# Conditioned transformer layer: causal attention, then a routed expert feed-forward network

A Trainium2 kernel in raw Bass, and a series of changes to it. Each change is traced through the code, then its result is given.

The kernel covers 4 batches and 16 heads as 64 attention units, then a feed-forward stage with eight routed experts. A Python list of events, `plan`, sets the schedule, and each engine's block walks it and issues its own part of each event. Most matrix products use three float32r matmuls on high and low halves of the operands. The events named in `MISC` share PSUM banks: the tensor engine counts finished products on `mf`, the scalar engine counts high-half copies on `mh`, and evacuations are counted on `me`. Waits on these counts and on dedicated semaphores such as `s_S`, `s_E` and `s_xg` order the reuse of banks and SBUF buffers.

## The inputs

The reference program's inputs, by name, type and shape:

~~~text
L0_attn_x: float32 [4, 512, 256]
L0_attn_W_K: float32 [16, 128, 256]
L0_attn_W_Q: float32 [16, 128, 256]
L0_attn_W_V: float32 [16, 128, 256]
L0_attn_W_O: float32 [256, 2048]
L0_ffn_down_w: float32 [256, 128]
L0_ffn_down_b: float32 [128]
L0_ffn_up_w: float32 [128, 256]
L0_ffn_up_b: float32 [256]
L0_ffn_router_w: float32 [256, 8]
L0_ffn_router_b: float32 [8]
L0_ffn_shared_w1: float32 [128, 128]
L0_ffn_shared_b1: float32 [128]
L0_ffn_shared_w2: float32 [128, 128]
L0_ffn_shared_b2: float32 [128]
L0_ffn_core_w: float32 [256, 256]
L0_ffn_core_b: float32 [256]
L0_ffn_e0_w1: float32 [128, 128]
L0_ffn_e0_b1: float32 [128]
L0_ffn_e0_w2: float32 [128, 128]
L0_ffn_e0_b2: float32 [128]
L0_ffn_e1_w1: float32 [128, 256]
L0_ffn_e1_b1: float32 [256]
L0_ffn_e1_w2: float32 [256, 128]
L0_ffn_e1_b2: float32 [128]
L0_ffn_e2_w1: float32 [128, 384]
L0_ffn_e2_b1: float32 [384]
L0_ffn_e2_w2: float32 [384, 128]
L0_ffn_e2_b2: float32 [128]
L0_ffn_e3_w1: float32 [128, 512]
L0_ffn_e3_b1: float32 [512]
L0_ffn_e3_w2: float32 [512, 128]
L0_ffn_e3_b2: float32 [128]
L0_ffn_e4_w1: float32 [128, 128]
L0_ffn_e4_b1: float32 [128]
L0_ffn_e4_w2: float32 [128, 128]
L0_ffn_e4_b2: float32 [128]
L0_ffn_e5_w1: float32 [128, 256]
L0_ffn_e5_b1: float32 [256]
L0_ffn_e5_w2: float32 [256, 128]
L0_ffn_e5_b2: float32 [128]
L0_ffn_e6_w1: float32 [128, 384]
L0_ffn_e6_b1: float32 [384]
L0_ffn_e6_w2: float32 [384, 128]
L0_ffn_e6_b2: float32 [128]
L0_ffn_e7_w1: float32 [128, 512]
L0_ffn_e7_b1: float32 [512]
L0_ffn_e7_w2: float32 [512, 128]
L0_ffn_e7_b2: float32 [128]
L0_c: float32 [4, 256]
L0_wmod: float32 [256, 1536]
~~~

## The kernel

This version passes the check below. Parts that the changes do not touch are left out, as marked.

~~~python
from contextlib import ExitStack
import concourse.bass as bass
from concourse import mybir
F32 = mybir.dt.float32
F32R = mybir.dt.float32r
U32 = mybir.dt.uint32
ALU = mybir.AluOpType
ACT = mybir.ActivationFunctionType
AX = mybir.AxisListType
B, S, D, H, DH = 4, 512, 256, 16, 128
NU = B * H
NG = 4
HID = [128, 256, 384, 512, 128, 256, 384, 512]
NC = sum(HID) // 128
ORDER = [3, 2, 0, 1, 4, 5, 6, 7]
PLACE = [n for n, e in enumerate(ORDER) for _ in range(HID[e] // 128)]
LAG = 4
FIRST_ACC = 6
EULER = 2.718281828459045
WARM = 60, 16, 12
INV = 1.0 / float(DH) ** 0.5
BIG = 3.0e38
F_W1, F_DOWN, F_CORE, F_SH1, F_SH2, F_UP, F_RT = 0, 2560, 2816, 3328, 3456, 3584, 3840
F_END = 3856
W2_END = NC * 128
C_ID, C_MASK, C_EXM, C_IOTA, C_COST, C_RB, C_ONE, C_END = 0, 128, 640, 800, 808, 816, 824, 832
B_DOWN, B_SH1, B_B1, B_SH2, B_END = 0, 1, 2, 22, 23
P_OFF = [0, 128, 384, 768]
S_AT = [(1, 0), (2, 256), (1, 128), (0, 0)]
S_ORDER = [(1, [0, 2]), (0, [3]), (2, [1])]
T_BLK = [(0, 4), (4, 3), (8, 2), (7, 1)]
def unit(u):
    return u // 16, (u % 16) // 4, u % 4
def attention_plan():
    pre, post = {}, {}
    fill = {}
    def put(where, i, *events):
        where.setdefault(i, []).extend(events)
    put(post, 0, ("ms",))
    for b in (1, 2, 3):
        i = (0, 2, 5)[b - 1]
        if b == 1:
            put(pre, i, ("h", b, 0))
            put(post, i, ("h", b, 1))
            continue
        fill[i] = [[("st", b, 0)], [("st", b, 1)], [("st", b, 2)], [("st", b, 3)]]
        fill[i + 1] = [[("nm", b, 0)], [("nm", b, 1)]]
        put(post, i + 1, ("h", b, 0))
        put(post, i + 2, ("h", b, 1))
    for n in range(4, 16):
        put(pre, 16 * (n // 4 - 1) + 5 + 2 * (n % 4), ("wh", n))
    for n in range(16, 20):
        put(pre, 34 + n, ("wh", n))
    for b in range(2):
        fill[54 + 4 * b] = [[("st", B + b, k)] for k in range(4)]
        fill[55 + 4 * b] = [[("nm", B + b, 0)], [("nm", B + b, 1)]]
        put(post, 55 + 4 * b, ("h2", b, 0))
        put(post, 56 + 4 * b, ("h2", b, 1))
    put(post, 60, ("wh", 20))
    plan = [("mod0",)] + [("st", 0, k) for k in range(4)] + [
        ("silu",), ("nb", 0), ("nm", 0, 0), ("nm", 0, 1), ("mod",), ("wh", 0), ("ld", 2),
        ("h", 0, 0), ("h", 0, 1), ("wh", 1), ("ld", 3),
        ("q", 0), ("st", 1, 0), ("st", 1, 1), ("k", 0), ("wh", 2), ("ld", 4), ("S", 0), ("st", 1, 2), ("st", 1, 3),
        ("q", 1), ("ri", 0), ("k", 1), ("norm", 0), ("nb", 1), ("ty", 0), ("nm", 1, 0), ("nm", 1, 1), ("v", 0, 0),
        ("mg",), ("tr", 0), ("S", 1), ("q", 2), ("ri", 1), ("k", 2), ("norm", 1), ("ty", 1), ("pt", 0), ("mh",), ("v", 0, 1),
        ("wh", 3), ("tr", 1)]
    loads = {0: [5]}
    for i, events in pre.items():
        for ev in events:
            if ev[0] == "wh":
                loads.setdefault(i + 1, []).append(ev[1] + 2)
    for i in range(NU - 3):
        steps = list(fill.get(i, []))
        def add(*events):
            for ev in events:
                plan.append(ev)
                if steps and ev[0] in ("S", "q", "wo", "z", "v"):
                    plan.extend(steps.pop(0))
        add(("S", i + 2), ("q", i + 3), ("ri", i + 2), ("k", i + 3), ("norm", i + 2))
        if i >= 2:
            add(("wo", i // 2 - 1, i % 2))
        add(("ty", i + 2), ("v", i // 2 + 1, i % 2), ("pt", i + 1))
        add(*pre.get(i, []))
        add(("z", i), ("tr", i + 2))
# ... lines 85 to 88 left out
    plan += [("S", u), ("wo", u // 2 - 2, 1), ("v", u // 2, 1), ("ex", u), ("ri", u), ("r", 0), ("rs", 0, 1),
             ("rs", 0, 2), ("pt", u - 1), ("ra",), ("wx", u // 2 - 2, 1), ("b1",)] + [("rs", 0, k) for k in range(3, 10)] + [
             ("dn", 0), ("z", u - 2)]
    return plan + [("norm", u), ("ty", u), ("tr", u), ("z", u - 1), ("ld", 22)]
def ffn_plan():
    last = NU // 2 - 1
    at = {}
    def put(t, j, *events):
        at.setdefault((t, j), []).extend(events)
    def router(b, steps, weights):
        first, exps, rest = steps
        put(*first, ("r", b))
        put(first[0], first[1] + 1, ("rs", b, 1), ("rs", b, 2))
        for c in range(4):
            put(exps[0], exps[1] + c, ("rp", b, c))
        for k, j in enumerate(rest[1], 3):
            put(rest[0], j, ("rs", b, k))
        put(*weights, ("wt", b))
    put(0, 0, ("rs", 0, 10), ("rs", 0, 11), ("rs", 0, 12))
    put(0, 1, ("wo", last - 1, 0), ("rs", 0, 13), ("rs", 0, 14))
    put(0, 2, ("wo", last - 1, 1), ("wh", 21))
    put(0, 3, ("pt", NU - 1), ("wt", 0), ("wl", 0), ("wl", 1), ("wl", 2))
    put(0, 4, ("wh", 22))
    router(1, ((0, 5), (0, 7), (0, (11, 11, 11, 12, 12, 14, 14, 16, 16, 16, 17, 17))), (0, 19))
    put(0, 6, ("z", NU - 1))
    put(0, 7, ("st", 6, 0), ("st", 6, 1))
    put(0, 8, ("wo", last, 0), ("st", 6, 2), ("st", 6, 3))
    put(0, 9, ("wo", last, 1), ("wl", 3), ("nb", 6))
    put(0, 10, ("nm", 6, 0))
    put(0, 11, ("nm", 6, 1), ("d0", 0))
    put(0, 12, ("d0", 1))
    put(0, 13, ("dn", 1))
    put(0, 14, ("h2", 2, 0), ("d0", 2))
    put(0, 15, ("h2", 2, 1), ("st", 7, 0))
    put(0, 16, ("st", 7, 1), ("st", 7, 2))
    put(0, 17, ("st", 7, 3), ("dta", 0))
    put(0, 18, ("nb", 7), ("dta", 1))
    put(0, 19, ("nm", 7, 0), ("dta", 2))
    put(0, 20, ("nm", 7, 1))
    put(1, 0, ("dt",))
    put(1, 3, ("h2", 3, 0))
    put(1, 4, ("h2", 3, 1), ("D", 0))
    put(1, 5, ("hs", 0, 0))
    put(1, 7, ("gx", 0, 0), ("hs", 0, 1))
    put(1, 9, ("gx", 0, 1))
    late = 14, 14, 14, 15, 15, 16, 16, 18, 18, 18, 19, 19
    router(2, ((1, 5), (1, 8), (1, late)), (2, 0))
    router(3, ((2, 4), (2, 5), (2, late)), (3, 0))
    for t in range(1, B):
        first = t == 1
        put(t, 0, ("xb", t - 1))
        put(t, 3, ("D", t))
        put(t, 6, ("o", t - 1))
        put(t, 11 if first else 7, ("up", t - 1, 0))
        put(t, 12 if first else 8, ("up", t - 1, 1))
        put(t, 12 if first else 9, ("hs", t, 0))
        put(t, 14 if first else 11, ("gx", t, 0), ("hs", t, 1))
        put(t, 17 if first else 14, ("gx", t, 1))
        if t + 1 < B:
            put(t, 17, ("dn", t + 1))
    put(B - 1, 16, ("xb", B - 1))
    chunks = B * (NC + 1)
    plan, later = [], []
    for n in range(chunks + LAG + 1):
        m = n - LAG
        if 0 <= m < chunks and EXP_OF(m) != EXP_OF(m + 1) and EXP_OF(m) != (0, 1) or m == FIRST_ACC:
            t, e = EXP_OF(m) if m != FIRST_ACC else (0, 1)
            plan.append(("acc", t, e))
            if e and 8 * t + e + 3 < 8 * B:
                later.append(8 * t + e + 3)
        while later and ("wt", later[0] // 8) in plan and ("wl", 3) in plan:
            plan.append(("wl", later.pop(0)))
        if n < chunks:
            plan.append(("w1", n))
        if LAG <= n < chunks + LAG:
            plan.append(("w2", m))
# ... lines 165 to 167 left out
def EXP_OF(n):
    t, j = divmod(n, NC + 1)
    return t, (0 if j == 0 else 1 + PLACE[j - 1])
MISC = {"h": True, "q": True, "k": True, "v": True, "z": True, "wo": False, "h2": True, "r": False,
        "dn": True, "up": False, "wt": False, "D": False, "mg": False, "ms": False, "dt": False}
BY_V = (0, 1, 21, 22)
ACT_NM = ((0, 1), (1, 0), (1, 1), (6, 0), (6, 1), (7, 0), (7, 1))
NB_AT = {0: 1, 1: 2, 6: 3, 7: 4}
OWN = [("acc", B - 1, 8)]
def build(nc, x, ct, wmod, wat, wfa, wfb, cst, bcol, b2, ub, cb, out, scr, scw):
# ... lines 178 to 196 left out
    with ExitStack() as ctx:
        def sb(name, cols, dt=F32, parts=128):
            return ctx.enter_context(nc.sbuf_tensor(name, [parts, cols], dt))
        def sem(name):
            return ctx.enter_context(nc.semaphore(name))
        hh, hl = sb("hh", 4096, F32R), sb("hl", 4096, F32R)
        W = [sb("W0", 8192, F32R), sb("W1", 8192, F32R)]
        X = sb("X", 4096)
# ... lines 205 to 228 left out
        with ExitStack() as att:
            def sa(name, cols, dt=F32):
                return att.enter_context(nc.sbuf_tensor(name, [128, cols], dt))
            qk = sa("qk", 2048, F32R)
            PB = sa("PB", 1280)
# ... lines 234 to 246 left out
        PS = [ctx.enter_context(nc.psum_tensor(f"S{n}", [128, 512], F32)) for n in range(3)]
        PT = [ctx.enter_context(nc.psum_tensor(f"T{n}", [128, 512], F32)) for n in range(2)]
        M = [ctx.enter_context(nc.psum_tensor(f"M{n}", [128, 512], F32)) for n in range(3)]
        HID_AT = PS + M[2:]
# ... lines 251 to 277 left out
        s_fin, s_out = sem("s_fin"), sem("s_out")
        def bank(ev):
            return (M + PT)[bank_no[ev]]
        def hi_done(eng, n):
            eng.wait_ge(s_w1, 1) if n == 1 else eng.wait_ge(s_wh, n + (n == 0))
        def lo_done(eng, n):
            if n in BY_V:
                eng.wait_ge(s_wd, 1 + BY_V.index(n))
            else:
                eng.wait_ge(s_wl, n - 1)
        def hT(b, k):
            s = slice(b * 1024 + k * 512, b * 1024 + k * 512 + 512)
            return hh[:, s], hl[:, s]
        def hTc(b, k, c):
            s = slice(b * 1024 + k * 512 + c * 128, b * 1024 + k * 512 + c * 128 + 128)
            return hh[:, s], hl[:, s]
        def wt(slot, at, n):
            return W[slot][:, at:at + n], W[slot][:, 4096 + at:4096 + at + n]
        def z_half(u, c2):
            e = u % 2
            return 2 * e + c2 if u // 2 % 2 == 0 else e + 2 * c2
        def zs(u):
            if u == NU - 2:
                both = ur[:, 1024:2048].rearrange("p (s a n) -> p s a n", s=2, a=2)
                return both[:, :, 0], both[:, :, 1]
            n, m = z_half(u, 0), z_half(u, 1)
            both = zt[:].rearrange("p (s a n) -> p s a n", s=4, a=2)[:, n:m + 1:m - n]
            return both[:, :, 0], both[:, :, 1]
        def zc(u, c2, c):
            if u == NU - 2:
                o = 1024 + c2 * 512 + 128 * c
                return ur[:, o:o + 128], ur[:, o + 256:o + 384]
            o = z_half(u, c2) * 512 + 128 * c
            return zt[:, o:o + 128], zt[:, o + 256:o + 384]
        def P_blocks(i, j0, n):
            a = P_OFF[i] + 128 * j0
            return PB[:, a:a + 128 * n].rearrange("p (j s c) -> p j c s", s=32, c=4)
        def Y_blocks(k, n):
            return Yt.rearrange("p (c k r) -> p k c r", c=4, k=10)[:, k:k + 3 * n - 2:3]
        def pt_block(t, j):
            k, n = T_BLK[j]
            return t[:].rearrange("p (b k r) -> p k b r", b=4, k=10)[:, k:k + n]
        def u_at(t):
            o = (t % 2) * 1024
            return ur[:, o:o + 512], ur[:, o + 512:o + 1024]
        def gx_at(t, k):
            o = (t % 2) * 1024 + k * 512
            return gxh[:, o:o + 512], gxl[:, o:o + 512]
        def acc_at(t):
            return stage[:, 1024 + (t % 2) * 512:1536 + (t % 2) * 512]
        def Gs(n):
            k = (n + 2) % 5
            if k == 4:
                return G4h[:], G4l[:]
            return Gr[:, k * 1024:k * 1024 + 512], Gr[:, k * 1024 + 512:k * 1024 + 1024]
        def wb_at(i):
            o = (i % 4 > 1) * 512
            return (gab if i % 4 in (0, 3) else tmp)[:, o:o + 512]
        def wT(t):
            return rows_r[0:96, (t % 2) * 512:512 + (t % 2) * 512]
        def wF(t):
            return fb[0:8, 0:512]
        def xn_at(ev):
            return stage[:, 0:1024] if ev[:2] in (("h2", 2), ("h2", 3)) else tmp[:]
        def lane(pair, a, n):
            return pair[0][:, a:a + n], pair[1][:, a:a + n]
        def piece(n):
            if n < 16:
                return wat[n // 4][:, (n % 4) * 1024:(n % 4) * 1024 + 1024], (n // 4) % 2, (n % 4) * 1024, 1024
            if n < 20:
                a = (n - 16) * 1024
                w = min(1024, F_END - a)
                return wfa[:, a:a + w], 0, a, w
            a = (n - 20) * 1024
            w = min(1024, W2_END - a)
            return wfb[:, a:a + w], 1, a, w
        def piece_after(n):
            if n < 8:
                return None
            if n < 20:
                return ("wo", 8 * (n // 4) - 9, 1)
            return (("q", NU - 1), ("k", NU - 1), ("v", NU // 2 - 1, 1))[n - 20]
# ... lines 360 to 362 left out
        def _(sp):
            def load(n):
                src, _, _, w = piece(n)
                sp.dma_start(stage[:, (n % 2) * 1024:(n % 2) * 1024 + w], src).then_inc(s_st[n % 2], 16)
            def load_x(b):
                sp.dma_start(X[:, b * 1024:b * 1024 + 1024], x[:, b * 1024:b * 1024 + 1024]).then_inc(s_x[b], 16)
# ... lines 369 to 377 left out
            for ev in plan:
# ... lines 379 to 390 left out
                elif ev[0] == "wl":
                    i = ev[1]
                    sp.wait_ge(s_ws[i // 8], 16)
                    if i in (0, 3):
                        sp.wait_ge(me, use[("wo", NU // 2 - 5 + 4 * (i == 3), 1)] + 1)
                    elif i < 3:
                        sp.wait_ge(mf, use[("h2", 1, 1)] + 1)
                    else:
                        sp.wait_ge(s_ac, acc_no[divmod(i - 4, 8)[0], (i - 4) % 8 + 1] + 1)
# ... lines 400 to 409 left out
                elif ev == ("z", NU - 1):
                    sp.wait_ge(s_gd, 32)
                    sp.wait_ge(s_pt[1], 64 * (NU // 2))
                    flat = scr[1].rearrange("(o b) n -> o (b n)", o=1)
                    sp.dma_start(gab[:, 1024:2048], flat.broadcast_to([128, 1024])).then_inc(s_gb, 16)
# ... lines 415 to 421 left out
        def _(pool):
# ... lines 423 to 431 left out
            for ev in plan:
# ... lines 433 to 438 left out
                if ev[0] == "mg":
# ... lines 440 to 450 left out
                    for n in range(2):
                        pool.dma_start(scr[n], fb[0:4, 256 * n:256 * n + 256]).then_inc(s_gd, 16)
                if ev[0] == "mh":
                    pool.wait_ge(s_gd, 32)
# ... lines 455 to 470 left out
                if ev == ("wh", 1):
                    _, slot, a, w = piece(1)
                    pool.wait_ge(s_st[1], 16)
                    pool.tensor_copy(wt(slot, a, w)[0], stage[:, 1024:2048]).then_inc(s_w1, 1)
                if ev[0] == "wh" and ev[1] not in BY_V:
                    n = ev[1]
# ... lines 477 to 481 left out
                if ev[0] == "wx" or ev[0] == "wo" and ("wx",) + ev[1:] not in plan:
                    _, p, c2 = ev
                    a = unit(2 * p)[1] * 1024 + c2 * 512
                    pool.wait_ge(me, use[("wo", p, c2)] + 1)
                    if p:
                        pool.wait_ge(s_y, 2 * p + c2 - 1)
# ... lines 488 to 496 left out
                if ev[0] == "hs":
                    _, t, k = ev
                    pool.wait_ge(me, use[("h2", t, 1)] + 1)
                    pool.wait_ge(mf, use[("h2", 3, 1)] + 1)
                    a, l = hT(t, k)
                    pool.wait_ge(s_xg, 2 * t + k)
# ... lines 503 to 515 left out
                if ev[0] == "up" and ev[1] < B - 1:
# ... lines 517 to 519 left out
                    pool.wait_ge(me, use[ev] + 1)
                    pool.tensor_tensor(y, y, fb[:, c * 512:c * 512 + 512], ALU.add).then_inc(s_fin, 1)
        @block.scalar
        def _(act):
            act.dma_start(sil[:, 0:8], ct).then_inc(s_ct, 16)
            def exps(u, ns):
                for n in ns:
                    bk, chunks = S_ORDER[n]
                    act.wait_ge(s_M, 3 * u + n + 1)
                    if u > 0 and n == 0:
                        act.wait_ge(s_ty, u)
                    for i in chunks:
                        w = 128 * (i + 1)
                        a = S_AT[i][1]
                        ins = act.activation(PB[:, P_OFF[i]:P_OFF[i] + w], PS[bk][:, a:a + w], ACT.Exp,
                                             bias=nb[:, i:i + 1], scale=-1.0, accum_out=sm[:, i:i + 1])
                    ins.then_inc(s_E, 1)
            for ev in plan:
                kind = ev[0]
                if kind == "mod0":
                    act.wait_ge(s_ct, 16)
                    act.activation(sil[:, 8:16], sil[:, 0:8], ACT.Exp, scale=-1.0).then_inc(s_sil, 1)
                elif kind == "b1":
                    act.wait_ge(s_bc, 16)
                    act.activation(g0[:, 0:20], bc[:, B_B1:B_B1 + 20], ACT.Gelu).then_inc(s_g0, 1)
                elif kind == "wh" and ev[1] != 1:
                    n = ev[1]
                    _, slot, a, w = piece(n)
                    act.wait_ge(s_st[n % 2], 16 * (n // 2 + 1))
                    if piece_after(n):
                        act.wait_ge(mf, use[piece_after(n)] + 1)
                    act.copy(wt(slot, a, w)[0], stage[:, (n % 2) * 1024:(n % 2) * 1024 + w]).then_inc(s_wh, 1)
                elif kind == "nm" and ev[1:] in ACT_NM:
                    _, n, k = ev
                    b = n % B
                    dst = stage if n >= 6 else tmp
                    act.wait_ge(s_nb, NB_AT[n])
                    if n == 6:
                        act.wait_ge(s_wd, 1 + BY_V.index(22))
                    elif n and k == 0:
                        act.wait_ge(mf, tmp_read[n - 1])
                    for c in (2 * k, 2 * k + 1):
                        s = slice(b * 1024 + 256 * c, b * 1024 + 256 * c + 256)
                        ins = act.activation(dst[:, 256 * c:256 * c + 256], X[:, s], ACT.Identity,
                                             bias=rs[:, 8 + c:9 + c], scale=rs[:, 4 + c:5 + c])
                    ins.then_inc(s_xn, 1)
                elif kind in ("h", "h2"):
                    _, b, k = ev
                    o = 0 if kind == "h" else 16
                    act.wait_ge(mf, use[ev] + 1)
                    if use[ev] == 0:
                        act.wait_ge(s_mc, 1)
                    bias = modt[:, o + 4 * k + b:o + 4 * k + b + 1]
                    scale = modt[:, o + 8 + 4 * k + b:o + 9 + 4 * k + b]
                    act.activation(hT(b, k)[0], bank(ev)[:], ACT.Identity, bias=bias, scale=scale).then_inc(mh, 1)
                    act.activation(bank(ev)[:], bank(ev)[:], ACT.Identity, bias=bias, scale=scale).then_inc(s_v, 1)
                elif kind == "norm":
                    u = ev[1]
                    act.wait_ge(s_ri, u + 1)
                    for i in (1, 0, 2, 3):
                        p = PB[:, P_OFF[i]:P_OFF[i] + 128 * (i + 1)]
                        act.activation(p, p, ACT.Copy, scale=ri[:, i:i + 1]).then_inc(s_P3, 1)
                elif kind in ("q", "k", "v", "z"):
                    act.wait_ge(mf, use[ev] + 1)
                    if kind == "q":
                        dst = qk[:, 0:512]
                    elif kind == "k":
                        dst = qk[:, 1024:1536]
                    elif kind == "v":
                        o = (ev[1] % 2) * 1024 + ev[2] * 512
                        dst = vh[:, o:o + 512]
                    else:
                        dst = zs(ev[1])[0]
                    src = bank(ev)[:].rearrange("p (s n) -> p s n", s=2) if kind == "z" else bank(ev)[:]
                    act.copy(dst, src).then_inc(mh, 1)
                    if kind == "q" and ev[1] >= 2:
                        exps(ev[1] - 1, [1, 2])
                elif kind == "ex" or kind == "S" and ev[1] < NU - 1:
                    u = ev[1]
                    exps(u, [0] if 1 <= u < NU - 1 else [0, 1, 2])
                elif kind == "ra":
                    act.wait_ge(s_rt, 3)
                    act.activation(rt[:, 64:96], rt[:, 32:64], ACT.Exp).then_inc(s_ra, 1)
                elif kind == "pt":
                    u = ev[1]
                    act.wait_ge(s_pt[u % 2], 64 * (u // 2 + 1))
                    for c in range(2):
                        s = slice(640 * c, 640 * c + 640)
                        act.copy(pth[u % 2][:, s], ptl[u % 2][:, s].bitcast(F32)).then_inc(s_ph, 1)
                elif kind == "dn":
                    t = ev[1]
                    act.wait_ge(mf, use[ev] + 1)
                    if t:
                        act.wait_ge(me, use[("dn", t - 1)] + 1)
                    act.activation(u_at(t)[0], bank(ev)[:], ACT.Gelu,
                                   bias=bc[:, B_DOWN:B_DOWN + 1]).then_inc(mh, 1)
                    act.activation(bank(ev)[:], bank(ev)[:], ACT.Gelu,
                                   bias=bc[:, B_DOWN:B_DOWN + 1]).then_inc(s_v, 1)
                elif kind == "gx":
                    _, t, k = ev
                    act.wait_ge(s_xl, 2 * t + k)
                    if t >= 2:
                        act.wait_ge(mf, use[("up", t - 2, 1)] + 1)
                    act.wait_ge(s_hs, 2 * t + k + 1)
                    act.activation(stage[:, 512:1024], stage[:, 0:512], ACT.Gelu).then_inc(s_v, 1)
                    act.activation(gx_at(t, k)[0], stage[:, 0:512], ACT.Gelu).then_inc(s_xg, 1)
                elif kind == "w1":
# ... lines 627 to 629 left out
                    if n == 3:
                        act.wait_ge(s_ty, NU)
                    act.wait_ge(s_f1, n + 1)
                    act.activation(Gs(n)[0], HID_AT[n % 4][:], ACT.Gelu, bias=bias).then_inc(s_gh, 1)
                    act.activation(HID_AT[n % 4][:], HID_AT[n % 4][:], ACT.Gelu, bias=bias).then_inc(s_v, 1)
        @block.tensor
        def _(pe):
            def mm3(o, lhs, rhs, start, stop, **kw):
                pe.matmul(o, lhs[0], rhs[0], start=start, stop=False, **kw)
                pe.matmul(o, lhs[0], rhs[1], start=False, stop=False, **kw)
                return pe.matmul(o, lhs[1], rhs[0], start=False, stop=stop, **kw)
            pe.wait_ge(s_z, 1)
            def warm(n):
                for _ in range(n):
                    pe.matmul(PT[0][:, 0:128], Dz[:], Dz[:], start=True, stop=True)
            warm(WARM[0])
            ln_no = 0
            for ev in plan:
                kind = ev[0]
                if kind in MISC:
                    m = use[ev]
                    o = bank(ev)
                    if used_before[ev] and kind != "dt":
                        pe.wait_ge(me, use[used_before[ev]] + 1)
                if kind == "mod":
                    pe.wait_ge(s_wm, 16)
                    pe.wait_ge(s_sil, 2)
                    wm = PB[:, 0:1024].rearrange("p (k n) -> p k n", k=2)
                    sl = sil[:, 16:24].rearrange("p (k n) -> p k n", k=2)
                    for n in range(4):
                        for k in range(2):
                            ins = pe.matmul(PS[0][:, 4 * n:4 * n + 4], wm[:, k, 128 * n:128 * n + 128], sl[:, k, :],
                                            start=(k == 0), stop=(k == 1))
                    ins.then_inc(s_mod, 1)
                    warm(WARM[1])
                elif kind == "mg":
                    pe.wait_ge(s_wm2, 16)
# ... lines 667 to 710 left out
                elif kind == "S":
# ... lines 712 to 717 left out
                    for n, (bk, chunks) in enumerate(S_ORDER):
                        if u > 0:
                            pe.wait_ge(s_E, 3 * u - 3 + n + 1)
                        for i in chunks:
                            a, w = S_AT[i][1], 128 * (i + 1)
                            ins = mm3(PS[bk][:, a:a + w], lane(q, 128 * i, 128), lane(kk, 0, w), True, True)
                        ins.then_inc(s_S, 1)
                elif kind == "z":
                    u = ev[1]
# ... lines 727 to 731 left out
                    else:
                        pe.wait_ge(s_pl, 2 * u + 2 - 2 * (u > NU - 2))
                    for j in range(4):
                        ins = mm3(o[:, 128 * j:512], (vh[:, va + 256 * j:va + 256 * j + 128],
# ... lines 736 to 749 left out
                elif kind == "r":
                    b = ev[1]
                    lo_done(pe, 19)
                    pe.wait_ge(me, use[("h2", b, 1)] + 1)
                    both = W[0][:].rearrange("p (a n) -> p a n", a=2)
                    for c in range(4):
# ... lines 756 to 761 left out
                elif kind == "dn":
                    t = ev[1]
                    lo_done(pe, 19)
                    pe.wait_ge(me, use[("h2", t, 1)] + 1)
                    for k in range(2):
                        ins = mm3(o[:], wt(0, F_DOWN + 128 * k, 128), hT(t, k), k == 0, k == 1)
                    ins.then_inc(mf, 1)
                elif kind == "w1":
                    n = ev[1]
                    t, j = divmod(n, NC + 1)
                    if j == 0:
                        pe.wait_ge(me, use[("dn", t)] + 1)
                    if n >= 4:
                        pe.wait_ge(s_gl, n - 3)
                    elif n == 3:
                        pe.wait_ge(me, use[last_of[2]] + 1)
                    else:
                        pe.wait_ge(s_E, 3 * NU)
                    a = F_SH1 if j == 0 else F_W1 + 128 * (j - 1)
                    mm3(HID_AT[n % 4][:], wt(0, a, 128), u_at(t), True, True).then_inc(s_f1, 1)
                elif kind == "w2":
                    n = ev[1]
                    t, j = divmod(n, NC + 1)
                    X_ = acc_no[EXP_OF(n)]
# ... lines 786 to 795 left out
                elif kind == "dta":
                    o = bank(("dt",))
                    if ev[1] == 0:
                        lo_done(pe, 22)
                        pe.wait_ge(s_gz, 1)
                        pe.wait_ge(me, use[used_before[("dt",)]] + 1)
                    for c in range(7 * ev[1], min(NC, 7 * ev[1] + 7)):
                        both = W[1][:].rearrange("p (a n) -> p a n", a=2)[:, :, 128 * c:128 * c + 128]
# ... lines 804 to 817 left out
                elif kind == "D":
                    t = ev[1]
                    pe.wait_ge(me, use[("wt", t)] + 1)
                    pe.wait_ge(me, use[("dt",)] + 1)
                    pe.matmul(o[:], Dm[:], wT(t), start=True, stop=True).then_inc(mf, 1)
                elif kind == "ug":
                    _, t, c2 = ev
                    o = bank(("up", t, c2))
                    pe.wait_ge(me, use[used_before[("up", t, c2)]] + 1)
                    pe.wait_ge(s_xl, 2 * t + 2)
                    for c in range(2):
# ... lines 829 to 844 left out
        def _(v):
            chain = [0]
            s_l = ctx.enter_context(nc.semaphore("s_l"))
            def link(ins):
                chain[0] += 1
                ins.then_inc(s_l, 1)
                v.wait_ge(s_l, chain[0])
            def bcast(ap, shape):
                return ap.broadcast_to(shape)
            def per(ap):
                return bcast(ap.rearrange("p (a n) -> p a n", n=1), [128, 4, 8])
            def router(ev, b, k):
                L, e0, pr = rt[:, 0:32], rt[:, 32:64], rt[:, 64:96]
                L3, e3, pr3 = (a.rearrange("p (a n) -> p a n", a=4) for a in (L, e0, pr))
                mx = rt[:, 96:100]
                ee, ga_, gb_ = rt[:, 168:172], rt[:, 172:176], rt[:, 176:180]
                rb, co, io = (cc[:, a:a + 8].rearrange("p (a n) -> p a n", a=1) for a in (C_RB, C_COST, C_IOTA))
                io4 = bcast(io, [128, 4, 8])
                top = [rt[:, 128 + 8 * c:136 + 8 * c] for c in range(4)]
                if k == 0:
                    v.wait_ge(mf, use[ev] + 1)
                    if b:
                        v.wait_ge(s_rt, 15 * b)
                    o = bank(ev)[:, 0:64].rearrange("p (a n) -> p a n", a=4)
                    link(v.tensor_tensor(L3, o[:, :, 0:8], bcast(rb, [128, 4, 8]), ALU.add))
                    v.tensor_tensor(L3, L3, o[:, :, 8:16], ALU.add).then_inc(me, 1)
                    v.wait_ge(me, use[ev] + 1)
                    return v.tensor_tensor(L3, L3, bcast(co, [128, 4, 8]), ALU.subtract)
                if k == 1:
                    return v.tensor_reduce(mx, L3, AX.X, ALU.max)
                if k == 2:
                    return v.tensor_tensor(e3, L3, per(mx), ALU.subtract)
                if k == 3:
                    v.wait_ge(s_le, 5 * b) if b else v.wait_ge(s_ra, 1)
                    return v.tensor_reduce(mx, pr3, AX.X, ALU.add)
                if k == 4:
                    return v.reciprocal(mx, mx)
                if k == 5:
                    return v.tensor_tensor(pr3, pr3, per(mx), ALU.mult)
                if k == 6:
                    for c in range(4):
                        ins = v.max(top[c], pr[:, 8 * c:8 * c + 8])
                    return ins
                if k == 7:
                    for c in range(4):
                        ins = v.max_index(ru[:, 8 * c:8 * c + 8], top[c], pr[:, 8 * c:8 * c + 8])
                    return ins
                if k == 8:
                    return v.tensor_copy(L, ru[:])
                if k == 9:
                    return v.tensor_tensor(rt[:, 160:164], rt[:, 129:160:8], rt[:, 128:160:8], ALU.subtract)
                if k == 10:
                    v.wait_ge(s_le, 5 * b + 1)
                    return v.tensor_scalar(ga_, ee, 1.0, None, ALU.add)
                if k == 11:
                    return v.reciprocal(ga_, ga_)
                if k == 12:
                    v.tensor_tensor(e3, io4, per(L[:, 0:32:8]), ALU.is_equal)
                    v.tensor_tensor(pr3, io4, per(L[:, 1:32:8]), ALU.is_equal)
                    return v.tensor_tensor(gb_, ga_, ee, ALU.mult)
                if k == 13:
                    v.tensor_tensor(e3, e3, per(ga_), ALU.mult)
                    return v.tensor_tensor(pr3, pr3, per(gb_), ALU.mult)
                w = wg[:, 32 * b:32 * b + 32]
                link(v.tensor_tensor(w.rearrange("p (a n) -> p a n", a=4), e3, pr3, ALU.add))
                w4 = w.rearrange("p (c a n) -> p c a n", c=4, a=1)
                o4 = wgw[:, 0:384].rearrange("p (c a n) -> p c a n", c=4, a=3)
                if b:
                    v.wait_ge(mf, use[("wt", b - 1)] + 1)
                link(v.tensor_copy(o4[:, :, 0:2, 0:8], w4.broadcast_to([128, 4, 2, 8])))
                return v.tensor_tensor(o4[:, :, 2:3, 0:8], w4, o4[:, :, 0:1, 0:8].bitcast(F32), ALU.subtract)
            def silu():
                v.wait_ge(s_ct, 16)
                v.wait_ge(s_sil, 1)
                link(v.tensor_scalar(sil[:, 16:24], sil[:, 8:16], 1.0, None, ALU.add))
                link(v.reciprocal(sil[:, 16:24], sil[:, 16:24]))
                v.tensor_tensor(sil[:, 16:24], sil[:, 16:24], sil[:, 0:8], ALU.mult).then_inc(s_sil, 1)
            xv = 0
            for ev in plan:
                kind = ev[0]
                if kind == "mod0":
                    v.memset(Dz[:], 0).then_inc(s_z, 1)
                elif kind == "mod":
                    v.wait_ge(s_mod, 1)
                    v.tensor_copy(modt[:, 0:8], PS[0][:, 0:8])
                    v.tensor_scalar(modt[:, 8:16], PS[0][:, 8:16], 1.0, None, ALU.add).then_inc(s_mc, 1)
                elif kind == "mg":
                    v.wait_ge(s_b, 48)
                    v.wait_ge(s_bc, 16)
                    v.tensor_tensor(oub[:], oub[:], gab[:, 0:256], ALU.add).then_inc(s_ob, 1)
                    v.tensor_scalar(bc[:, B_SH2:B_SH2 + 1], bc[:, B_SH2:B_SH2 + 1], 0.1, None, ALU.mult).then_inc(s_ob, 1)
                    v.wait_ge(mf, use[ev] + 1)
                    v.tensor_copy(fb[0:4, 0:512], bank(ev)[0:4, :]).then_inc(me, 1)
                elif kind == "ms":
                    v.wait_ge(mf, use[ev] + 1)
                    v.tensor_copy(modt[:, 16:24], bank(ev)[:, 0:8])
                    v.tensor_scalar(modt[:, 24:32], bank(ev)[:, 8:16], 1.0, None, ALU.add).then_inc(me, 1)
                elif kind == "wh" and ev[1] in BY_V:
                    n = ev[1]
                    _, slot, a, w = piece(n)
                    hi, lo = wt(slot, a, w)
                    hi_done(v, n)
                    v.tensor_tensor(lo, stage[:, (n % 2) * 1024:(n % 2) * 1024 + w], hi.bitcast(F32), ALU.subtract)\
                     .then_inc(s_wd, 1)
                elif kind == "silu":
                    silu()
                elif kind == "st":
                    _, n, k = ev
                    b = n % B
# ... lines 954 to 991 left out
                elif kind in ("h", "h2"):
                    _, b, k = ev
                    hi, lo = hT(b, k)
                    xv += 1
                    v.wait_ge(mh, rd[ev] + 1)
                    v.wait_ge(s_v, xv)
                    v.tensor_tensor(lo, bank(ev)[:], hi.bitcast(F32), ALU.subtract).then_inc(me, 1)
                elif kind in ("q", "k", "v", "z"):
                    v.wait_ge(mh, rd[ev] + 1)
                    if kind == "q":
                        hi, lo = qk[:, 0:512], qk[:, 512:1024]
# ... lines 1003 to 1012 left out
                elif kind == "S":
# ... lines 1014 to 1018 left out
                    for n, (bk, chunks) in enumerate(S_ORDER):
                        v.wait_ge(s_S, 3 * u + n + 1)
                        for i in chunks:
                            a, w = S_AT[i][1], 128 * (i + 1)
# ... lines 1023 to 1026 left out
                elif kind == "ri":
                    u = ev[1]
                    v.wait_ge(s_E, 3 * u + 3)
                    if u:
                        v.wait_ge(s_P3, 4 * u)
                    v.reciprocal(ri[:], sm[:]).then_inc(s_ri, 1)
                elif kind == "ty":
                    u = ev[1]
# ... lines 1035 to 1042 left out
                elif ev == ("pt", NU - 2):
                    for c in range(2):
                        s = slice(640 * c, 640 * c + 640)
                        v.wait_ge(s_ph, 2 * NU - 3 + c)
                        v.tensor_tensor(ptl[0][:, s], ptl[0][:, s].bitcast(F32), pth[0][:, s].bitcast(F32),
                                        ALU.subtract).then_inc(s_pv, 1)
# ... lines 1049 to 1062 left out
                elif kind in ("r", "rs"):
# ... lines 1064 to 1068 left out
                    if k:
                        v.wait_ge(s_rt, 15 * b + k)
                    router(ev, b, k).then_inc(s_rt, 1)
                elif kind == "d0":
                    k = ev[1]
# ... lines 1074 to 1098 left out
                elif kind == "wt":
                    v.wait_ge(mf, use[ev] + 1)
                    if ev[1] == 0:
                        v.wait_ge(s_y, 2 * (NU // 2 - 2) + 1)
                    else:
                        v.wait_ge(s_ws[ev[1] - 1], 16)
# ... lines 1105 to 1110 left out
                elif kind == "D":
                    t = ev[1]
                    if t == 0:
                        v.wait_ge(s_pa, 8)
                        v.wait_ge(mf, use[ev] + 1)
                        v.tensor_tensor(acc_at(t), acc_at(t), bank(ev)[:], ALU.add).then_inc(me, 1)
                    else:
                        v.wait_ge(mf, use[ev] + 1)
                        if t >= 2:
                            v.wait_ge(s_oc, t - 1)
                        v.tensor_scalar(acc_at(t), bank(ev)[:], bc[:, B_SH2:B_SH2 + 1], None, ALU.add).then_inc(me, 1)
                elif kind == "acc" and ev not in OWN:
                    _, t, e = ev
                    n = acc_no[(t, e)]
                    v.wait_ge(s_o, n + 1)
                    if e == 0:
                        if t == 0:
                            v.wait_ge(s_wd, 1 + BY_V.index(21))
                            v.tensor_scalar(acc_at(t), PT[n % 2][:], 0.1, bc[:, B_SH2:B_SH2 + 1], ALU.mult,
                                            ALU.add).then_inc(s_ac, 1)
# ... lines 1131 to 1141 left out
                elif kind == "o" and ev[1] == B - 1:
# ... lines 1143 to 1146 left out
                    v.wait_ge(s_pa, i)
                    v.wait_ge(mf, use[("up", t - 1, 1)] + 1)
                    for c in (0, 256):
                        q, y = prod[:, (i % 2) * 512 + c:(i % 2) * 512 + c + 256], acc_at(t)[:, c:c + 256]
# ... lines 1151 to 1155 left out
                elif kind == "o":
# ... lines 1157 to 1159 left out
                    else:
                        v.wait_ge(s_pa, 8 * t + 8)
                        v.wait_ge(mf, use[("up", t - 1, 1)] + 1)
                    link(v.tensor_copy(oh[:], acc_at(t)))
                    v.tensor_tensor(ol[:], acc_at(t), oh[:].bitcast(F32), ALU.subtract).then_inc(s_oc, 1)
                elif kind == "dn":
                    v.wait_ge(mh, rd[ev] + 1)
                    xv += 1
                    v.wait_ge(s_v, xv)
                    hi, lo = u_at(ev[1])
                    v.tensor_tensor(lo, bank(ev)[:], hi.bitcast(F32), ALU.subtract).then_inc(me, 1)
                elif kind == "gx":
                    _, t, k = ev
# ... lines 1173 to 1203 left out
def kernel(**inputs):
# ... lines 1205 to 1207 left out
    A = {k: np.asarray(v) for k, v in inputs.items()}
    f = "L0_ffn_"
    def rowsplit(w):
        k = w.shape[0] // 128
        return w.reshape(k, 128, -1).transpose(1, 0, 2).reshape(128, -1)
    def perhead(w):
        return w.reshape(4, 4, 128, 2, 128).transpose(0, 4, 3, 1, 2).reshape(4, 128, 1024)
# ... lines 1215 to 1232 left out
    cst[32:48, C_ONE:C_ONE + 8] = np.tile(np.eye(8), (2, 1))
# ... lines 1234 to 1245 left out
    for name, a in ins.items():
        arrays["in_" + name] = np.ascontiguousarray(a)
        aps[name] = nc.dram_tensor("in_" + name, a.shape, F32, kind="ExternalInput").ap()
    out = nc.dram_tensor("out_0", (128, 4096), F32, kind="ExternalOutput").ap()
    scr = nc.dram_tensor("scr", (2, 4, 256), F32, kind="Internal").ap()
    scw = nc.dram_tensor("scw", (8 * B, 512), F32, kind="Internal").ap()
# ... lines 1252 to 1256 left out
~~~

## The check

Each version is built for the chip and then run in the instruction-level simulator with its race detector on. The run must end, and the outputs must be finite and agree with the reference within bounds. A version can fail by a data race (a PSUM bank conflict among them), a semaphore race, a deadlock, NaN or inf, wrong values, a read of memory that it has not written, or a refusal by the build. The simulator fills memory that was never written with NaN and refuses most reads of bytes that still belong to an earlier tile.

## Change 1, to the kernel above

~~~diff
--- before.py
+++ after.py
@@ -17,7 +17,7 @@
 LAG = 4
 FIRST_ACC = 6
 EULER = 2.718281828459045
-WARM = 60, 16, 12
+WARM = 60, 0, 12
 INV = 1.0 / float(DH) ** 0.5
 BIG = 3.0e38
 F_W1, F_DOWN, F_CORE, F_SH1, F_SH2, F_UP, F_RT = 0, 2560, 2816, 3328, 3456, 3584, 3840
@@ -45,8 +45,7 @@
             continue
         fill[i] = [[("st", b, 0)], [("st", b, 1)], [("st", b, 2)], [("st", b, 3)]]
         fill[i + 1] = [[("nm", b, 0)], [("nm", b, 1)]]
-        put(post, i + 1, ("h", b, 0))
-        put(post, i + 2, ("h", b, 1))
+        fill[i + 2] = [[], [], [("h", b, 0)], [("h", b, 1)]]
     for n in range(4, 16):
         put(pre, 16 * (n // 4 - 1) + 5 + 2 * (n % 4), ("wh", n))
     for n in range(16, 20):
@@ -60,9 +59,9 @@
     plan = [("mod0",)] + [("st", 0, k) for k in range(4)] + [
         ("silu",), ("nb", 0), ("nm", 0, 0), ("nm", 0, 1), ("mod",), ("wh", 0), ("ld", 2),
         ("h", 0, 0), ("h", 0, 1), ("wh", 1), ("ld", 3),
-        ("q", 0), ("st", 1, 0), ("st", 1, 1), ("k", 0), ("wh", 2), ("ld", 4), ("S", 0), ("st", 1, 2), ("st", 1, 3),
-        ("q", 1), ("ri", 0), ("k", 1), ("norm", 0), ("nb", 1), ("ty", 0), ("nm", 1, 0), ("nm", 1, 1), ("v", 0, 0),
-        ("mg",), ("tr", 0), ("S", 1), ("q", 2), ("ri", 1), ("k", 2), ("norm", 1), ("ty", 1), ("pt", 0), ("mh",), ("v", 0, 1),
+        ("q", 0), ("k", 0), ("st", 1, 0), ("st", 1, 1), ("ob",), ("wh", 2), ("ld", 4), ("S", 0), ("st", 1, 2), ("st", 1, 3),
+        ("q", 1), ("ri", 0), ("k", 1), ("norm", 0), ("nb", 1), ("ty", 0), ("nm", 1, 0), ("nm", 1, 1),
+        ("mg",), ("tr", 0), ("S", 1), ("v", 0, 0), ("q", 2), ("ri", 1), ("k", 2), ("norm", 1), ("ty", 1), ("pt", 0), ("mh",), ("v", 0, 1),
         ("wh", 3), ("tr", 1)]
     loads = {0: [5]}
     for i, events in pre.items():
@@ -549,6 +548,10 @@
                     if piece_after(n):
                         act.wait_ge(mf, use[piece_after(n)] + 1)
                     act.copy(wt(slot, a, w)[0], stage[:, (n % 2) * 1024:(n % 2) * 1024 + w]).then_inc(s_wh, 1)
+                elif kind == "mg":
+                    act.wait_ge(mf, use[ev] + 1)
+                    act.wait_ge(me, use[ev])
+                    act.copy(fb[0:4, 0:512], bank(ev)[0:4, :]).then_inc(me, 1)
                 elif kind == "nm" and ev[1:] in ACT_NM:
                     _, n, k = ev
                     b = n % B
@@ -582,6 +585,8 @@
                 elif kind in ("q", "k", "v", "z"):
                     act.wait_ge(mf, use[ev] + 1)
                     if kind == "q":
+                        if ev[1] in (1, 3):
+                            act.wait_ge(s_S, 3 * ev[1])
                         dst = qk[:, 0:512]
                     elif kind == "k":
                         dst = qk[:, 1024:1536]
@@ -644,7 +649,11 @@
                     pe.matmul(PT[0][:, 0:128], Dz[:], Dz[:], start=True, stop=True)
             warm(WARM[0])
             ln_no = 0
-            for ev in plan:
+            order = list(plan)
+            for u in (0, 2):
+                order.remove(("q", u + 1))
+                order.insert(order.index(("S", u)), ("q", u + 1))
+            for ev in order:
                 kind = ev[0]
                 if kind in MISC:
                     m = use[ev]
@@ -928,13 +937,11 @@
                     v.wait_ge(s_mod, 1)
                     v.tensor_copy(modt[:, 0:8], PS[0][:, 0:8])
                     v.tensor_scalar(modt[:, 8:16], PS[0][:, 8:16], 1.0, None, ALU.add).then_inc(s_mc, 1)
-                elif kind == "mg":
+                elif kind == "ob":
                     v.wait_ge(s_b, 48)
                     v.wait_ge(s_bc, 16)
                     v.tensor_tensor(oub[:], oub[:], gab[:, 0:256], ALU.add).then_inc(s_ob, 1)
                     v.tensor_scalar(bc[:, B_SH2:B_SH2 + 1], bc[:, B_SH2:B_SH2 + 1], 0.1, None, ALU.mult).then_inc(s_ob, 1)
-                    v.wait_ge(mf, use[ev] + 1)
-                    v.tensor_copy(fb[0:4, 0:512], bank(ev)[0:4, :]).then_inc(me, 1)
                 elif kind == "ms":
                     v.wait_ge(mf, use[ev] + 1)
                     v.tensor_copy(modt[:, 16:24], bank(ev)[:, 0:8])
~~~

The change drops the second warm-up, spreads later h steps through fill, moves mg's copy to the scalar engine and its oub and bc work to an ob step, reorders the opening plan, and issues q(1) and q(3) before S(0) and S(2) on the tensor engine. Two things are to be checked: whether me still counts evacuations in plan order, and whether qk is overwritten only after S has read it.

Counting MISC events from zero along the new plan, k(1) is number 5, mg is 6 and v(0,0) is 7. The scalar engine's mg copy stands behind `act.wait_ge(me, use[ev])`, so six earlier evacuations have counted. The eighth increment is the vector engine's for v(0,0), behind `v.wait_ge(mh, rd[ev] + 1)`. That `mh` comes from a scalar copy queued after mg's, and the Trainium skill's PSUM page calls ScalarE's queue strict FIFO. On the tensor engine, `order` carries q only across S and st events, which are not in MISC. Both `mf` and `me` therefore keep plan order.

S(0) and S(2) now follow the next q's matmuls, so that q's `mf` no longer covers them. `act.wait_ge(s_S, 3 * ev[1])` asks for 3 before q(1) and 9 before q(3). Each S adds three, one per entry of `S_ORDER`, and the same page has MATMULs complete in program order. The low half, `qk[:, 512:1024]`, waits for `mh` from that same copy. S(2) needs `s_E` of 4 to 6, from unit 1's exponentials, which the scalar engine issues before q(3), so no circle closes.

Verdict: it passes the check.

Result: the version passed the check.

## Change 2, to the kernel above

This one passes the check and is taken as given; a later change starts from it.

~~~diff
--- before.py
+++ after.py
@@ -106,34 +106,32 @@
         put(*weights, ("wt", b))
     put(0, 0, ("rs", 0, 10), ("rs", 0, 11), ("rs", 0, 12))
     put(0, 1, ("wo", last - 1, 0), ("rs", 0, 13), ("rs", 0, 14))
-    put(0, 2, ("wo", last - 1, 1), ("wh", 21))
-    put(0, 3, ("pt", NU - 1), ("wt", 0), ("wl", 0), ("wl", 1), ("wl", 2))
-    put(0, 4, ("wh", 22))
-    router(1, ((0, 5), (0, 7), (0, (11, 11, 11, 12, 12, 14, 14, 16, 16, 16, 17, 17))), (0, 19))
-    put(0, 6, ("z", NU - 1))
-    put(0, 7, ("st", 6, 0), ("st", 6, 1))
-    put(0, 8, ("wo", last, 0), ("st", 6, 2), ("st", 6, 3))
+    put(0, 2, ("wh", 21))
+    put(0, 3, ("pt", NU - 1))
+    put(0, 4, ("wo", last - 1, 1), ("wh", 22))
+    router(1, ((0, 5), (0, 6), (0, (9, 9, 9, 11, 11, 12, 12, 14, 14, 14, 15, 15))), (0, 19))
+    put(0, 5, ("wt", 0), ("wl", 0), ("wl", 1), ("wl", 2))
+    put(0, 6, ("d0", 0))
+    put(0, 7, ("z", NU - 1), ("st", 6, 0), ("st", 6, 1), ("d0", 1))
+    put(0, 8, ("wo", last, 0), ("st", 6, 2), ("st", 6, 3), ("d0", 2))
     put(0, 9, ("wo", last, 1), ("wl", 3), ("nb", 6))
     put(0, 10, ("nm", 6, 0))
-    put(0, 11, ("nm", 6, 1), ("d0", 0))
-    put(0, 12, ("d0", 1))
-    put(0, 13, ("dn", 1))
-    put(0, 14, ("h2", 2, 0), ("d0", 2))
-    put(0, 15, ("h2", 2, 1), ("st", 7, 0))
-    put(0, 16, ("st", 7, 1), ("st", 7, 2))
-    put(0, 17, ("st", 7, 3), ("dta", 0))
-    put(0, 18, ("nb", 7), ("dta", 1))
-    put(0, 19, ("nm", 7, 0), ("dta", 2))
-    put(0, 20, ("nm", 7, 1))
-    put(1, 0, ("dt",))
-    put(1, 3, ("h2", 3, 0))
-    put(1, 4, ("h2", 3, 1), ("D", 0))
-    put(1, 5, ("hs", 0, 0))
-    put(1, 7, ("gx", 0, 0), ("hs", 0, 1))
-    put(1, 9, ("gx", 0, 1))
-    late = 14, 14, 14, 15, 15, 16, 16, 18, 18, 18, 19, 19
-    router(2, ((1, 5), (1, 8), (1, late)), (2, 0))
-    router(3, ((2, 4), (2, 5), (2, late)), (3, 0))
+    put(0, 11, ("dn", 1), ("nm", 6, 1))
+    put(0, 12, ("h2", 2, 0))
+    put(0, 14, ("h2", 2, 1), ("st", 7, 0))
+    put(0, 15, ("st", 7, 1), ("st", 7, 2))
+    put(0, 16, ("st", 7, 3), ("dta", 0))
+    put(0, 17, ("nb", 7), ("dta", 1))
+    put(0, 18, ("nm", 7, 0), ("dta", 2))
+    put(0, 19, ("nm", 7, 1))
+    put(0, 20, ("dt",))
+    put(1, 0, ("h2", 3, 0))
+    put(1, 3, ("h2", 3, 1))
+    put(1, 4, ("D", 0), ("hs", 0, 0))
+    put(1, 6, ("gx", 0, 0), ("hs", 0, 1))
+    put(1, 8, ("gx", 0, 1))
+    router(2, ((1, 5), (1, 7), (1, (12, 12, 12, 14, 14, 15, 15, 16, 16, 16, 17, 17))), (1, 20))
+    router(3, ((2, 4), (2, 5), (2, (11, 11, 11, 12, 12, 14, 14, 15, 15, 15, 16, 16))), (2, 19))
     for t in range(1, B):
         first = t == 1
         put(t, 0, ("xb", t - 1))
~~~

## Change 3, on top of change 2

~~~diff
--- before.py
+++ after.py
@@ -137,9 +137,9 @@
         put(t, 0, ("xb", t - 1))
         put(t, 3, ("D", t))
         put(t, 6, ("o", t - 1))
-        put(t, 11 if first else 7, ("up", t - 1, 0))
-        put(t, 12 if first else 8, ("up", t - 1, 1))
-        put(t, 12 if first else 9, ("hs", t, 0))
+        put(t, 11 if first else 8, ("up", t - 1, 0))
+        put(t, 12 if first else 9, ("up", t - 1, 1))
+        put(t, 10 if first else 9, ("hs", t, 0))
         put(t, 14 if first else 11, ("gx", t, 0), ("hs", t, 1))
         put(t, 17 if first else 14, ("gx", t, 1))
         if t + 1 < B:
~~~

In the rescheduled ffn_plan, the change moves the two up steps one slot later for t of 2 and 3, and moves hs(1, 0) from slot 12 to slot 10, ahead of up(0, 0). Two things are to be checked: whether stage[:, 0:512] is no longer needed by gx(0, 1) when hs(1, 0) writes it, and whether each up bank stays unshared from up's matmuls until its evacuation.

In the version it starts from, gx(0,1) stands at slot 8 of t = 1. On the scalar engine it reads `stage[:, 0:512]` twice, and the second read, into `gx_at(t, k)[0]`, carries `.then_inc(s_xg, 1)`. On the Pool engine hs(1,0) waits `pool.wait_ge(s_xg, 2 * t + k)`, which is 2. That count needs gx(0,0) and gx(0,1), and ScalarE's queue is strict FIFO by the Trainium skill's PSUM page, so both reads precede the write. The wait can be met: gx(0,1) needs `s_hs` of 2, from hs(0,0) at slot 4 and hs(0,1) at slot 6, and `s_xl` of 1, the count after gx(0,0). The last h2 step, h2(3,1), is at slot 3.

Each moved up starts behind `pe.wait_ge(me, use[used_before[ev]] + 1)`. For t = 2 the other bank users are D(2) at slot 3, r(3) at 4, dn(3) at 17 and wt(3) at 19; for t = 3 there is D(3) at 3. Moving up from slots 7 and 8 to 8 and 9 passes none of them, and the pair keeps its order. The extra slot brings in no sharer, and a bank's next user still waits for up's `me`.

Verdict: it passes the check.

Result: the version passed the check.

## Change 4, to the kernel above

~~~diff
--- before.py
+++ after.py
@@ -139,9 +139,9 @@
         put(t, 0, ("xb", t - 1))
         put(t, 3, ("D", t))
         put(t, 6, ("o", t - 1))
-        put(t, 11 if first else 7, ("up", t - 1, 0))
-        put(t, 12 if first else 8, ("up", t - 1, 1))
-        put(t, 12 if first else 9, ("hs", t, 0))
+        put(t, 11 if first else 8, ("up", t - 1, 0))
+        put(t, 12 if first else 9, ("up", t - 1, 1))
+        put(t, 10 if first else 9, ("hs", t, 0))
         put(t, 14 if first else 11, ("gx", t, 0), ("hs", t, 1))
         put(t, 17 if first else 14, ("gx", t, 1))
         if t + 1 < B:
~~~

The change moves the two up steps one slot later for t of 2 and 3, and moves hs(1, 0) from slot 12 to slot 10, one slot after gx(0, 1) and ahead of up(0, 0). Two things are to be checked: whether the mf and me counts still match the new order of up among bank users, and whether hs(1, 0) writes stage[:, 0:512] only after gx(0, 1) has finished reading it.

`MISC` lists up but neither hs nor gx. For t = 2 the printed steps put wt(2) at slot 0, D(2) at 3, r(3) at 4 and dn(3) at 17; for t = 3, wt(3) at 0 and D(3) at 3. Moving up from slots 7 and 8 to 8 and 9 passes none of these, and for t = 1 the pair stays at 11 and 12. The sequence of bank users is unchanged, so the numbers in `use` still fit the increments. Each moved up still waits for `me` of its bank's previous user, and the extra slot brings in no sharer. Users of up also stay behind it: o(2) at (3, 6) and gx(3,0) at (3, 11) wait on `mf` for up(1,1), now at (2, 9).

The scalar engine's gx(0,1) reads `stage[:, 0:512]` in two activations, and the second carries `.then_inc(s_xg, 1)`. The Pool engine's hs(1,0) waits `pool.wait_ge(s_xg, 2 * t + k)`, which is 2, the total after gx(0,0) and gx(0,1). ScalarE's queue is strict FIFO by the Trainium skill's PSUM page, so the first read is over too. gx(0,1) itself needs `s_hs` of 2, from slots 5 and 7, and `s_xl` of 1, the count after gx(0,0), so the Pool engine's earlier wait is met without hs(1,0) or up(0,0).

Verdict: it passes the check.

Result: the version passed the check.
